# A change to a kernel

A Trainium2 kernel in raw Bass. Each change is traced through the code before it is run; then its result is given, and at the end why.

## The inputs

From the reference program:

~~~python
kernel_name = 'mk_flamingo_gated_d1_seqx_r2_573eb0'
~~~

The reference program's inputs, by name, type and shape:

~~~text
x: float32 [16, 512, 1024]
ctx_2048: float32 [16, 512, 1024]
g_xattn: float32 [1]
g_ffn: float32 [1]
L0_xattn_ssm_kernel: float32 [64, 1024]
L0_xattn_D: float32 [64]
L0_ffn_gate_w: float32 [1024, 7]
L0_ffn_expert_bias: float32 [7]
L0_ffn_shared_w1: float32 [1, 1024, 1024]
L0_ffn_shared_w2: float32 [1, 512, 1024]
L0_ffn_routed_w1: float32 [7, 1024, 1024]
L0_ffn_routed_w2: float32 [7, 512, 1024]
~~~

## The kernel

This version passes the check below. Parts that the changes do not touch are left out, as marked.

~~~python
import math
import numpy as np
import concourse.bass as bass
from concourse import mybir
from contextlib import ExitStack
F32 = mybir.dt.float32
F32R = mybir.dt.float32r
I32 = mybir.dt.int32
ALU = mybir.AluOpType
ACT = mybir.ActivationFunctionType
AX = mybir.AxisListType
P = 128
BANK = 512
HD = 8
PAIRS = HD * (HD + 1) // 2
EPS = 1e-5
LN = slice(0, 2)
PAD = 1152
class Pool:
    def __init__(self, nc, ctx, tag):
        self.nc, self.ctx, self.tag = nc, ctx, tag
    def sb(self, name, shape, dt=F32):
        return self.ctx.enter_context(self.nc.sbuf_tensor(f"{self.tag}_{name}", shape, dt))
    def ps(self, name, shape, dt=F32):
        return self.ctx.enter_context(self.nc.psum_tensor(f"{self.tag}_{name}", shape, dt))
    def sem(self, name):
        return self.ctx.enter_context(self.nc.semaphore(f"{self.tag}_{name}"))
def identity_steps(nc, pool, ident, made):
    nc.gpsimd.memset(ident[:, :], 0.0).then_inc(made, 1)
    pool.wait_ge(made, 1)
    nc.gpsimd.affine_select(out=ident[:, :], in_=ident[:, :], compare_op=ALU.not_equal, fill=1.0,
                            base=0, pattern=[[-1, P]], channel_multiplier=1).then_inc(made, 1)
def prepare_filters(nc, ssm_kernel, D, filt_hi, filt_lo, z_d, out):
    H, L = ssm_kernel.shape
    T = z_d.shape[0] - P
    with ExitStack() as ctx:
# ... lines 37 to 41 left out
        zero = m.sb("zero", [P, L])
# ... lines 43 to 46 left out
        def _(sp):
            sp.wait_ge(cleared, 1)
            sp.dma_start(full[:, P - 1:P - 1 + L], ssm_kernel).then_inc(loaded, 16)
            sp.dma_start(d[:, :], D.rearrange("(h a) -> h a", a=1)).then_inc(loaded, 16)
            sp.wait_ge(zeroed, 1)
            sp.dma_start(z_d[T:T + P, :], zero[:, :]).then_inc(stored, 16)
            sp.dma_start(out[T:T + P, :], zero[:, :]).then_inc(stored, 16)
            sp.wait_ge(split, 1)
            sp.dma_start(filt_hi, hi[:, :].bitcast(F32)).then_inc(stored, 16)
            sp.dma_start(filt_lo, lo[:, :].bitcast(F32)).then_inc(stored, 16)
            sp.wait_ge(stored, 64)
        @block.vector
        def _(dve):
            nc.vector.memset(full[:, :], 0.0).then_inc(cleared, 1)
            nc.vector.memset(zero[:, :], 0.0).then_inc(zeroed, 1)
            dve.wait_ge(loaded, 32)
            nc.vector.tensor_tensor(full[:, P - 1:P], full[:, P - 1:P], d[:, :], ALU.add).then_inc(tapped, 1)
            dve.wait_ge(tapped, 1)
# ... lines 65 to 71 stand in the diff
    G = NT // 2
    E = gate_w.shape[1]
    NB = B // 2
# ... lines 75 to 81 stand in the diff
        return bass.AP(filt.tensor, 0, [[PAD, H], [1, P], [1, L]])
# ... lines 83 to 90 stand in the diff
        kv_hi = [m.sb(f"kv_hi{u}", [P, NT, B, PAIRS], F32R) for u in range(2)]
        kv_lo = [m.sb(f"kv_lo{u}", [P, NT, B, PAIRS], F32R) for u in range(2)]
        tz_hi = [m.sb(f"tz_hi{u}", [P, L], F32R) for u in range(2)]
        tz_lo = [m.sb(f"tz_lo{u}", [P, L], F32R) for u in range(2)]
# ... lines 95 to 153 stand in the diff
        def wait(eng, sem, value):
# ... lines 155 to 319 stand in the diff
                                        kv[:, :, :, :].rearrange("p t b i -> p (t b i)"),
                                        kv_hi[u][:, keys_of(half)].rearrange("p t b i -> p (t b i)").bitcast(F32),
# ... lines 322 to 328 stand in the diff
                for i in range(HD):
                    n = HD - i
                    last = nc.vector.tensor_tensor(prod[:, :, i:HD, i], ys[:, :, off[i]:off[i] + n],
                                                   qs[:, :, i:i + 1].to_broadcast([P, G * B, n]), ALU.mult)
                    if n > 1:
                        last = nc.vector.tensor_tensor(prod[:, :, i, i + 1:HD], ys[:, :, off[i] + 1:off[i] + n],
                                                       qs[:, :, i + 1:HD], ALU.mult)
# ... lines 336 to 357 stand in the diff
            dve.wait_ge(const, 48)
            def step(h, u, ahead, back, back2):
# ... lines 360 to 367 stand in the diff
                if ahead:
# ... lines 369 to 390 stand in the diff
                    wait(pe, y_set, NT * h + a - 1)
                    for c in range(a + 1):
                        for half in range(2):
                            acc = psY[a % 2][:, half, 0:NB * PAIRS]
                            d = (a - c) * P
                            hi = kv_hi[u][:, NT - 1 - c, half * NB:(half + 1) * NB, :].rearrange("p b i -> p (b i)")
                            lo = kv_lo[u][:, NT - 1 - c, half * NB:(half + 1) * NB, :].rearrange("p b i -> p (b i)")
                            nc.tensor.matmul(acc, tz_hi[u][:, d:d + P], hi, start=(c == 0), stop=False)
# ... lines 399 to 464 stand in the diff
    BIG = float(1 << 22)
    with ExitStack() as ctx:
        m = Pool(nc, ctx, "rte")
        raw = m.sb("raw", [P, H, E])
        aff = m.sb("aff", [P, E, H])
        rank = m.sb("rank", [P, E, H])
        cmp = m.sb("cmp", [P, E, H])
        score = m.sb("score", [P, E, H])
        over = m.sb("over", [P, E, H])
        ties = m.sb("ties", [P, E, H])
        scan = [m.sb(f"scan{u}", [P, E, H]) for u in range(2)]
        slot = m.sb("slot", [P, E, H])
        a = m.sb("a", [P, E, H])
# ... lines 478 to 490 left out
        base = m.sb("base", [P, E])
        room = m.sb("room", [P, E])
        ones = m.sb("ones", [P, P])
# ... lines 494 to 498 left out
        before = m.sb("before", [P, P])
# ... lines 500 to 505 left out
        psC = m.ps("psC", [P, E])
        psR = m.ps("psR", [P, E * H])
# ... lines 508 to 512 left out
        def _(sp):
            sp.dma_start(raw[:, :, :], logit_d).then_inc(loaded, 16)
        @block.gpsimd
        def _(pool):
            nc.gpsimd.iota(irow[:, :], [[0, P]], base=0, channel_multiplier=1).then_inc(numbered, 1)
            nc.gpsimd.iota(icol[:, :], [[1, P]], base=0, channel_multiplier=0).then_inc(numbered, 1)
            nc.gpsimd.iota(itok[:, :], [[HD, H]], base=0, channel_multiplier=1).then_inc(numbered, 1)
            nc.gpsimd.iota(iexp[:, :], [[slots, E]], base=0, channel_multiplier=0).then_inc(numbered, 1)
        @block.scalar
        def _(act):
            act.wait_ge(loaded, 16)
            nc.scalar.activation(aff[:, :, :], raw[:, :, :].rearrange("p h e -> p e h"), ACT.Exp,
                                 scale=-1.0).then_inc(negexp, 1)
        @block.tensor
        def _(pe):
            with pe.Fori(0, TALLIES) as i:
                pe.wait_ge(counted, i + 1)
                nc.tensor.matmul(psC[:, :], ones[:, :], count[:, :], start=True, stop=True).then_inc(tallied, 1)
            pe.wait_ge(counted, TALLIES + 1)
            nc.tensor.matmul(psC[:, :], ones[:, :], count[:, :], start=True, stop=True).then_inc(tallied, 1)
            for n, what in enumerate((ties, slot)):
# ... lines 534 to 541 left out
        def _(dve):
            done = [0]
            def link(ins):
                done[0] += 1
                ins.then_inc(dch, 1)
                dve.wait_ge(dch, done[0])
            v = nc.vector
            dve.wait_ge(numbered, 4)
            v.memset(ones[:, :], 1.0)
# ... lines 551 to 585 left out
            with dve.Fori(0, TALLIES) as i:
                def step(ins, n):
                    ins.then_inc(dch, 1)
                    dve.wait_ge(dch, i * STEPS + (linked + n))
# ... lines 590 to 592 left out
                v.tensor_reduce(count[:, :], cmp[:, :, :], AX.X, ALU.add).then_inc(counted, 1)
# ... lines 594 to 603 left out
            v.tensor_reduce(count[:, :], over[:, :, :], AX.X, ALU.add).then_inc(counted, 1)
            dve.wait_ge(tallied, TALLIES + 1)
            link(v.tensor_scalar(room[:, :], psC[:, :], -1.0, float(capacity), ALU.mult, ALU.add))
            def earlier(what, n):
# ... lines 608 to 614 left out
                v.tensor_tensor(scan[0][:, :, :], scan[0][:, :, :], what[:, :, :], ALU.subtract).then_inc(counted, 1)
# ... lines 616 to 653 left out
def experts(nc, zT_d, z_d, slot_of, pay, list_d, g_ffn, shared_w1, shared_w2, routed_w1, routed_w2, out,
            slots, H):
    D, F2 = shared_w1.shape[1:]
    F = F2 // 2
    E = routed_w1.shape[0]
    C, FC = D // P, F // P
    GE = 5
    M = slots // (2 * GE)
    TILES = E * 2 * GE
    GS = H // 2
    HALF = D // 2
    B = P // HD
    T = B * H * HD
    assert slots == 2 * GE * M and M <= P and HALF <= BANK and GS % 2 == 0 and GS >= 6 and E % 2 == 1
    o_rows = out[0:T, :].rearrange("(b h j) l -> h b j l", b=B, j=HD)
    with ExitStack() as ctx:
# ... lines 670 to 685 left out
        ident = m.sb("ident", [P, P])
        g = m.sb("g", [P, 1])
        tg = m.sb("tg", [P, 1])
        lists = m.sb("lists", [M, TILES, 2], I32)
        scale = m.sb("scale", [M, TILES])
# ... lines 691 to 696 left out
        psT = m.ps("psT", [P, 2, BANK])
# ... lines 698 to 706 left out
        z_turned = m.sem("z_turned")
# ... lines 708 to 714 left out
        res_in = [m.sem(f"res_in{t}") for t in range(2)]
# ... lines 716 to 727 left out
        def wait(eng, sem, value):
            if not (isinstance(value, int) and value <= 0):
                eng.wait_ge(sem, value)
# ... lines 731 to 751 left out
        def _(sp):
# ... lines 753 to 765 left out
            def residual(k):
                for t in range(2):
                    wait(sp, stored[t], 16 * k)
                    sp.dma_start(y[t][:, :], o_rows[2 * k + t]).then_inc(res_in[t], 16)
# ... lines 770 to 773 left out
            sp.dma_start(g[:, :], g_ffn.rearrange("(a e) -> a e", a=1).to_broadcast([P, 1])).then_inc(const, 16)
# ... lines 775 to 797 left out
        def _(pool):
            identity_steps(nc, pool, ident, made)
            nc.gpsimd.iota(lists[:, :, 0], [[0, TILES]], base=T, channel_multiplier=1).then_inc(list_made, 1)
            nc.gpsimd.memset(lists[:, :, 1], 0).then_inc(list_made, 1)
            pool.wait_ge(list_init, 16)
            def scatter_column(h):
                for n in range(2):
                    wait(pool, scattered[1 - n], h * 16 + 16 * n)
# ... lines 806 to 828 left out
            def scatter(k):
                r = k - GS
                for t in range(2):
# ... lines 832 to 835 left out
                    nc.gpsimd.indirect_dma_start(out, bass.IndirectOffsetOnAxis(add_i[t][:, 0:1], 0),
                                                 y[t][0:M, :], None, compute_op=ALU.add).then_inc(added, 16)
# ... lines 838 to 852 left out
        def _(act):
            act.wait_ge(const, 16)
            nc.scalar.activation(tg[:, :], g[:, :], ACT.Tanh).then_inc(gate, 1)
            def w1_high(n):
                act.wait_ge(w1_in, 16 * (n + 1))
                for c in range(C):
                    nc.scalar.activation(w1h[:, c, :], raw1[:, c, :], ACT.Copy).then_inc(w1h_set, 1)
            def w2_high(n, c, k):
                if c == 0:
                    act.wait_ge(w2_in, 16 * (n + 1))
                    wait(act, down, 4 * k)
                nc.scalar.activation(w2h[:, c, :], raw2[:, c, :], ACT.Copy).then_inc(w2h_set, 1)
            def split(k, u, t, kind):
                w = width(kind)
                wait(act, up, FC * (k - 1))
                if kind == "shared":
                    act.wait_ge(z_in[t], 16 * (k + 1))
                    nc.scalar.activation(zh[u][:, :, t * w:(t + 1) * w],
                                         zin[t][:, :].rearrange("p (c n) -> p c n", c=C), ACT.Copy).then_inc(zh_set, 1)
                else:
                    act.wait_ge(z_turned, 2 * (k - GS) + (t + 1))
                    nc.scalar.activation(zh[u][:, :, t * w:(t + 1) * w].rearrange("p (b c) n -> p b c n", b=2),
                                         psT[:, :, 0:C // 2 * w].rearrange("p b (c n) -> p b c n", n=w),
                                         ACT.Copy).then_inc(zh_set, 1)
            def swish(k, j, w):
                act.wait_ge(up, FC * k + (j + 1))
                wait(act, gated, FC * k + (j - 1))
                nc.scalar.activation(act_s[j % 2][:, 0:2 * w], ps1[j % 2][:, 1, 0:2 * w], ACT.Silu).then_inc(silu, 1)
            def high(k, u, j, w):
                act.wait_ge(gated, FC * k + (j + 1))
                wait(act, down, 4 * (k - 1))
                nc.scalar.activation(hh[u][:, j, 0:2 * w], hid[j % 2][:, 0:2 * w], ACT.Copy).then_inc(hh_set, 1)
# ... lines 885 to 919 left out
        def _(dve):
            def w1_low(n, c):
                dve.wait_ge(w1h_set, C * n + (c + 1))
                nc.vector.tensor_tensor(w1l[:, c, :], raw1[:, c, :], w1h[:, c, :].bitcast(F32),
                                        ALU.subtract).then_inc(w1l_set, 1)
            def w2_low(n, c):
                dve.wait_ge(w2h_set, FC * n + (c + 1))
                nc.vector.tensor_tensor(w2l[:, c, :], raw2[:, c, :], w2h[:, c, :].bitcast(F32),
                                        ALU.subtract).then_inc(w2l_set, 1)
            def split(k, u, t, kind):
                w = width(kind)
                dve.wait_ge(zh_set, 2 * k + (t + 1))
                if kind == "shared":
                    nc.vector.tensor_tensor(zl[u][:, :, t * w:(t + 1) * w],
                                            zin[t][:, :].rearrange("p (c n) -> p c n", c=C),
                                            zh[u][:, :, t * w:(t + 1) * w].bitcast(F32),
                                            ALU.subtract).then_inc(zl_set, 1)
                else:
                    nc.vector.tensor_tensor(zl[u][:, :, t * w:(t + 1) * w].rearrange("p (b c) n -> p b c n", b=2),
                                            psT[:, :, 0:C // 2 * w].rearrange("p b (c n) -> p b c n", n=w),
                                            zh[u][:, :, t * w:(t + 1) * w].rearrange("p (b c) n -> p b c n", b=2).bitcast(F32),
                                            ALU.subtract).then_inc(zl_set, 1)
            def gate_up(k, j, w):
                dve.wait_ge(silu, FC * k + (j + 1))
                wait(dve, hl_set, FC * k + (j - 1))
                nc.vector.tensor_tensor(hid[j % 2][:, 0:2 * w], ps1[j % 2][:, 0, 0:2 * w],
                                        act_s[j % 2][:, 0:2 * w], ALU.mult).then_inc(gated, 1)
            def low(k, u, j, w):
                dve.wait_ge(hh_set, FC * k + (j + 1))
                nc.vector.tensor_tensor(hl[u][:, j, 0:2 * w], hid[j % 2][:, 0:2 * w],
                                        hh[u][:, j, 0:2 * w].bitcast(F32), ALU.subtract).then_inc(hl_set, 1)
            def result(k, t, half, kind):
                dve.wait_ge(down, 4 * k + (2 * t + half + 1))
                cols = slice(half * HALF, (half + 1) * HALF)
                if kind == "shared":
                    dve.wait_ge(res_in[t], 16 * k + 16)
                    nc.vector.scalar_tensor_tensor(out=y[t][:, cols], in0=ps2[t][:, half, 0:HALF], scalar=tg[:, 0:1],
                                                   in1=y[t][:, cols], op0=ALU.mult, op1=ALU.add).then_inc(y_set, 1)
                else:
                    r = k - GS
                    dve.wait_ge(y_free, 2 * r + (t + 1))
                    nc.vector.tensor_scalar(y[t][0:M, cols], ps2[t][0:M, half, 0:HALF],
                                            scale[:, bass.ds(2 * r + t, 1)], None, ALU.mult).then_inc(y_set, 1)
# ... lines 963 to 968 left out
            def group(k, u, n, i, kind, next_kind):
                w = width(kind)
                first = isinstance(i, int) and i == 0
# ... lines 972 to 981 left out
            def after_shared():
                results(GS - 1, "shared", 1, list(range(C // 2, C)))
                dve.wait_ge(list_in, 16)
                nc.vector.tensor_scalar(scale[:, :], lists[:, :, 1].bitcast(F32), tg[0:M, 0:1], None,
                                        ALU.mult).then_inc(scaled, 1)
                dve.wait_ge(scaled, 1)
            def after(n, k, u, last):
                results(k, "routed", n + 1, [] if last else list(range(C // 2, C)))
# ... lines 990 to 996 left out
        def _(pe):
            def turn(k, t):
# ... lines 999 to 1001 left out
                for c in range(C):
                    cc = c % (C // 2)
                    last = nc.tensor.transpose(psT[:, c // (C // 2), cc * M:(cc + 1) * M],
                                               zin[t][0:M, c * P:(c + 1) * P], ident[0:M, 0:M])
                last.then_inc(z_turned, 1)
            def first_product(k, u, j, w):
                wait(pe, gated, FC * k + (j - 1))
                for b in range(2):
                    acc = ps1[j % 2][:, b, 0:2 * w]
                    cols = slice(b * F + j * P, b * F + (j + 1) * P)
                    for c in range(C):
                        nc.tensor.matmul(acc, w1h[:, c, cols], zh[u][:, c, 0:2 * w], start=(c == 0), stop=False)
                        nc.tensor.matmul(acc, w1h[:, c, cols], zl[u][:, c, 0:2 * w], start=False, stop=False)
                        last = nc.tensor.matmul(acc, w1l[:, c, cols], zh[u][:, c, 0:2 * w],
                                                start=False, stop=(c == C - 1))
                last.then_inc(up, 1)
            def second_product(k, u, w):
                pe.wait_ge(hh_set, FC * k + FC)
                pe.wait_ge(hl_set, FC * k + FC)
                for t in range(2):
                    rows = slice(t * w, (t + 1) * w)
                    for half in range(2):
                        wait(pe, y_set, 4 * k - 4 + (2 * t + half + 1))
                        acc = ps2[t][0:w, half, 0:HALF]
                        cols = slice(half * HALF, (half + 1) * HALF)
                        for f in range(FC):
                            nc.tensor.matmul(acc, hh[u][:, f, rows], w2h[:, f, cols], start=(f == 0), stop=False)
                            nc.tensor.matmul(acc, hh[u][:, f, rows], w2l[:, f, cols], start=False, stop=False)
                            last = nc.tensor.matmul(acc, hl[u][:, f, rows], w2h[:, f, cols],
                                                    start=False, stop=(f == FC - 1))
                        last.then_inc(down, 1)
            def group(k, u, n, i, kind, next_kind):
                w = width(kind)
                if isinstance(i, int) and i == 0:
# ... lines 1036 to 1038 left out
                pe.wait_ge(zl_set, 2 * k + 2)
                for j in range(FC):
                    first_product(k, u, j, w)
                    if next_kind == "routed" and j % 2 == 0:
                        turn(k + 1, j // 2)
                if not (isinstance(i, int) and i == 0):
                    if i == 1:
                        pe.wait_ge(w2h_set, FC * n + FC)
                        pe.wait_ge(w2l_set, FC * n + FC)
                    second_product(k - 1, 1 - u, w)
            def after_shared():
                second_product(GS - 1, 1, P)
            def after(n, k, u, last):
# ... lines 1052 to 1058 stand in the diff
    capacity = max(1, T // E)
    slots = -(-capacity // 10) * 10
    def scratch(name, shape, dt=F32):
        return nc.dram_tensor(name, shape, dt).ap()
    filt_hi, filt_lo = scratch("filt_hi", (H, PAD)), scratch("filt_lo", (H, PAD))
    z_d = scratch("z_d", (T + P, L))
    zT_d = scratch("zT_d", (H, P, L // P, P))
# ... lines 1066 to 1092 stand in the diff
    return np.ascontiguousarray(r.results[0]["out_0"][:B * S].reshape(B, S, L))
~~~

## The check

Each version is built for the chip and then run in the instruction-level simulator with its race detector on. The run must end, and the outputs must be finite and agree with the reference within bounds. A version can fail by a data race, a semaphore race, a deadlock, NaN or inf, wrong values, a read of memory that it has not written, or a refusal by the build. The simulator fills memory that was never written with NaN and refuses most reads of bytes that still belong to an earlier tile.

## Change 1, to the kernel above

~~~diff
--- before.py
+++ after.py
@@ -65,7 +65,7 @@
             nc.vector.tensor_copy(hi[:, :], full[:, :]).then_inc(rounded, 1)
             dve.wait_ge(rounded, 1)
             nc.vector.tensor_tensor(lo[:, :], full[:, :], hi[:, :].bitcast(F32), ALU.subtract).then_inc(split, 1)
-def gated_conv(nc, x, ctx_rev, g_xattn, gate_w, expert_bias, filt_hi, filt_lo, z_d, zT_d, logit_d, out):
+def gated_conv(nc, x, xT, cT, g_xattn, gate_w, expert_bias, filt_hi, filt_lo, z_d, zT_d, logit_d, out):
     B, S, L = x.shape
     H = S // HD
     NT = L // P
@@ -75,7 +75,6 @@
     assert B * HD == P and H % 2 == 0 and H >= 6
     off = [sum(HD - r for r in range(i)) for i in range(HD)]
     x_rows = x.rearrange("b (h j) l -> h b j l", j=HD)
-    c_rows = ctx_rev.rearrange("b (h j) l -> h b j l", j=HD)
     z_rows = z_d[0:B * S, :].rearrange("(b h j) l -> h b j l", b=B, j=HD)
     o_rows = out[0:B * S, :].rearrange("(b h j) l -> h b j l", b=B, j=HD)
     def toeplitz(filt):
@@ -83,8 +82,7 @@
     t_hi, t_lo = toeplitz(filt_hi), toeplitz(filt_lo)
     with ExitStack() as ctx:
         m = Pool(nc, ctx, "att")
-        xq = m.sb("xq", [P, L])
-        cn = m.sb("cn", [P, L])
+        xn = m.sb("xn", [P, L])
         kT = m.sb("kT", [P, NT, B, HD])
         qT = [m.sb(f"qT{u}", [P, NT, B, HD]) for u in range(2)]
         kv = m.sb("kv", [P, G, B, PAIRS])
@@ -95,59 +93,60 @@
         y = [m.sb(f"y{u}", [P, NT, B, PAIRS]) for u in range(2)]
         prod = m.sb("prod", [P, G * B, HD, HD])
         oT = m.sb("oT", [P, NT, B * HD])
-        x1 = [m.sb(f"x1_{u}", [P, L]) for u in range(2)]
-        z = [m.sb(f"z{u}", [P, L]) for u in range(2)]
-        zT = m.sb("zT", [P, NT, P])
+        x1 = m.sb("x1", [P, L])
+        z = m.sb("z", [P, L])
+        zT = [m.sb(f"zT{u}", [P, NT, P]) for u in range(2)]
         ident = m.sb("ident", [P, P])
+        ones = m.sb("ones", [P, P])
         gw = m.sb("gw", [P, NT, E])
         bias = m.sb("bias", [P, E])
         g = m.sb("g", [P, 1])
         tg = m.sb("tg", [P, 1])
-        st = m.sb("st", [P, 2, 6])
-        mv = m.sb("mv", [P, 2])
-        rstd = m.sb("rstd", [P, 1])
-        st2 = m.sb("st2", [P, 2, 6])
-        mv2 = m.sb("mv2", [P, 2])
-        rstd2 = m.sb("rstd2", [P, 1])
         eps = m.sb("eps", [P, 1])
         minus_half = m.sb("minus_half", [P, 1])
         logit = m.sb("logit", [P, H, E])
+        stats = [m.sb(f"stats{k}", [P, 2, 6]) for k in range(2)]
+        mv = [m.sb(f"mv{k}", [P, 2]) for k in range(2)]
+        root = [m.sb(f"root{k}", [P, 2]) for k in range(2)]
+        diag = [m.sb(f"diag{k}", [P, 2, P]) for k in range(2)]
+        spread = [m.sb(f"spread{k}", [P, 2, P]) for k in range(2)]
+        minus = m.sb("minus", [P, 1])
         psY = [m.ps(f"psY{u}", [P, 2, BANK]) for u in range(2)]
-        psT = m.ps("psT", [P, NT * P])
         psO = m.ps("psO", [P, L])
+        psB = m.ps("psB", [P, 2, 2 * P])
+        psL = m.ps("psL", [P, E])
         const = m.sem("const")
         made = m.sem("made")
+        oned = m.sem("oned")
         gate = m.sem("gate")
         passed = m.sem("passed")
-        x_in, c_in = m.sem("x_in"), m.sem("c_in")
+        xn_in, kT_in, x1_in = m.sem("xn_in"), m.sem("kT_in"), m.sem("x1_in")
+        xT_in = [m.sem(f"xT_in{u}") for u in range(2)]
+        rT_in = [m.sem(f"rT_in{u}") for u in range(2)]
         tz_in = [m.sem(f"tz_in{u}") for u in range(2)]
-        res_in = [m.sem(f"res_in{u}") for u in range(2)]
-        z_out = [m.sem(f"z_out{u}") for u in range(2)]
-        x1_out = [m.sem(f"x1_out{u}") for u in range(2)]
-        zT_out = m.sem("zT_out")
-        l_out = m.sem("l_out")
-        c_turned = m.sem("c_turned")
-        q_turned = m.sem("q_turned")
-        z_turned = m.sem("z_turned")
+        z_out, x1_out, l_out = m.sem("z_out"), m.sem("x1_out"), m.sem("l_out")
+        zT_out = [m.sem(f"zT_out{u}") for u in range(2)]
         o_turned = m.sem("o_turned")
         y_done = m.sem("y_done")
         l_done = m.sem("l_done")
-        kT_set = m.sem("kT_set")
-        qT_set = m.sem("qT_set")
-        zT_set = m.sem("zT_set")
+        spread_done = [m.sem(f"spread_done{k}") for k in range(2)]
+        spread_set = [m.sem(f"spread_set{k}") for k in range(2)]
         y_set = m.sem("y_set")
         hi_set = m.sem("hi_set")
+        z_set = m.sem("z_set")
+        minus_set = m.sem("minus_set")
         kv_set = m.sem("kv_set")
+        rooted = [m.sem(f"rooted{k}") for k in range(2)]
+        q_set = m.sem("q_set")
+        zT_set = m.sem("zT_set")
         lo_set = m.sem("lo_set")
-        ln1 = m.sem("ln1")
-        ln2 = m.sem("ln2")
-        root1 = m.sem("root1")
-        root2 = m.sem("root2")
+        told = [m.sem(f"told{k}") for k in range(2)]
         multiplied = m.sem("multiplied")
         summed = m.sem("summed")
+        x1_set = m.sem("x1_set")
+        x1T_set = m.sem("x1T_set")
         l_set = m.sem("l_set")
-        LN1 = 4
-        LN2 = 5
+        ROOT = 5
         block = ctx.enter_context(nc.Block())
         def keys_of(half):
             return slice((1 - half) * G, (2 - half) * G)
@@ -155,165 +154,213 @@
             if not (isinstance(value, int) and value <= 0):
                 eng.wait_ge(sem, value)
         def steady(eng, step):
-            step(0, 0, True, False, False)
-            step(1, 1, True, True, False)
-            with eng.Fori(1, H // 2 - 1) as pair:
+            for h in range(4):
+                step(h, h % 2, True, h >= 1, h >= 2)
+            with eng.Fori(2, H // 2 - 1) as pair:
                 h = 2 * pair
                 step(h, 0, True, True, True)
                 step(h + 1, 1, True, True, True)
             step(H - 2, 0, True, True, True)
             step(H - 1, 1, False, True, True)
+        def uses(n, u):
+            return 8 * (n - u) + 16
         @block.sync
         def _(sp):
             sp.dma_start(gw[:, :, :], gate_w.rearrange("(c p) e -> p c e", p=P)).then_inc(const, 16)
             sp.dma_start(bias[:, :], expert_bias.rearrange("(a e) -> a e", a=1).to_broadcast([P, E])).then_inc(const, 16)
             sp.dma_start(g[:, :], g_xattn.rearrange("(a e) -> a e", a=1).to_broadcast([P, 1])).then_inc(const, 16)
-            def load_x(h):
-                wait(sp, q_turned, h)
-                sp.dma_start(xq[:, :], x_rows[h]).then_inc(x_in, 16)
-            def load_c(h):
-                wait(sp, c_turned, h)
-                sp.dma_start(cn[:, :], c_rows[h]).then_inc(c_in, 16)
+            def load_stats(h):
+                wait(sp, told[0], 3 * h - 1)
+                sp.dma_start(xn[:, :], x_rows[h]).then_inc(xn_in, 16)
+            def load_keys(h):
+                wait(sp, kv_set, 2 * h)
+                sp.dma_start(kT[:, :, :, :].rearrange("p t b i -> p t (b i)"), cT[h]).then_inc(kT_in, 16)
+            def load_queries(h, u):
+                wait(sp, multiplied, 2 * (h - 1))
+                sp.dma_start(qT[u][:, :, :, :].rearrange("p t b i -> p t (b i)"), xT[h]).then_inc(xT_in[u], 16)
             def load_filter(h, u):
                 wait(sp, y_done, NT * (h - 1))
                 sp.dma_start(tz_hi[u][:, :].bitcast(F32), t_hi[h]).then_inc(tz_in[u], 16)
                 sp.dma_start(tz_lo[u][:, :].bitcast(F32), t_lo[h]).then_inc(tz_in[u], 16)
-            load_c(0)
-            load_x(0)
+            def load_residual_T(h, u):
+                if not (isinstance(h, int) and h < 2):
+                    sp.wait_ge(zT_out[u], uses(h - 2, u))
+                    sp.wait_ge(l_done, h - 1)
+                sp.dma_start(zT[u][:, :, :], xT[h]).then_inc(rT_in[u], 16)
+            def load_residual(h):
+                wait(sp, x1_out, 16 * h)
+                wait(sp, z_set, h)
+                sp.dma_start(x1[:, :], x_rows[h]).then_inc(x1_in, 16)
+            def store_x1(h):
+                sp.wait_ge(x1_set, h + 1)
+                sp.dma_start(o_rows[h], x1[:, :]).then_inc(x1_out, 16)
+            def store_z(h):
+                sp.wait_ge(z_set, h + 1)
+                sp.dma_start(z_rows[h], z[:, :]).then_inc(z_out, 16)
+            def store_zT(h, u):
+                sp.wait_ge(zT_set, 2 * h + 2)
+                sp.dma_start(zT_d[h], zT[u][:, :, :]).then_inc(zT_out[u], 16)
+            load_keys(0)
             load_filter(0, 0)
-            load_c(1)
+            load_stats(0)
+            load_keys(1)
             def step(h, u, ahead, back, back2):
+                if back2:
+                    store_x1(h - 2)
                 if ahead:
-                    load_x(h + 1)
                     load_filter(h + 1, 1 - u)
+                load_queries(h, u)
+                if ahead:
+                    load_stats(h + 1)
+                if back:
+                    load_residual_T(h - 1, 1 - u)
                 if back2:
-                    sp.wait_ge(x1_out[u], 8 * (h - u))
-                sp.dma_start(x1[u][:, :], x_rows[h]).then_inc(res_in[u], 16)
-                if back2:
-                    sp.wait_ge(zT_set, h - 1)
-                    sp.dma_start(zT_d[h - 2], zT[:, :, :]).then_inc(zT_out, 16)
+                    store_zT(h - 2, u)
+                    store_z(h - 2)
+                if back:
+                    load_residual(h - 1)
                 if not (isinstance(h, int) and h >= H - 2):
-                    load_c(h + 2)
-                if back:
-                    sp.wait_ge(ln2, LN2 * h - (LN2 - 1))
-                    sp.dma_start(o_rows[h - 1], x1[1 - u][:, :]).then_inc(x1_out[1 - u], 16)
-                    sp.wait_ge(ln2, LN2 * h)
-                    sp.dma_start(z_rows[h - 1], z[1 - u][:, :]).then_inc(z_out[1 - u], 16)
+                    load_keys(h + 2)
             steady(sp, step)
-            sp.wait_ge(ln2, LN2 * H)
-            sp.dma_start(o_rows[H - 1], x1[1][:, :]).then_inc(x1_out[1], 16)
-            sp.dma_start(z_rows[H - 1], z[1][:, :]).then_inc(z_out[1], 16)
-            for h in (H - 2, H - 1):
-                sp.wait_ge(zT_set, h + 1)
-                sp.dma_start(zT_d[h], zT[:, :, :]).then_inc(zT_out, 16)
+            store_x1(H - 2)
+            load_residual_T(H - 1, 1)
+            store_zT(H - 2, 0)
+            store_z(H - 2)
+            load_residual(H - 1)
+            store_x1(H - 1)
+            store_zT(H - 1, 1)
+            store_z(H - 1)
             sp.wait_ge(l_set, H)
             sp.dma_start(logit_d, logit[:, :, :]).then_inc(l_out, 16)
             for u in range(2):
-                sp.wait_ge(x1_out[u], 8 * H)
-                sp.wait_ge(z_out[u], 8 * H)
-            sp.wait_ge(zT_out, 16 * H)
+                sp.wait_ge(zT_out[u], 8 * H)
+            sp.wait_ge(x1_out, 16 * H)
+            sp.wait_ge(z_out, 16 * H)
             sp.wait_ge(l_out, 16)
         @block.gpsimd
         def _(pool):
             identity_steps(nc, pool, ident, made)
             nc.gpsimd.memset(eps[:, :], EPS).then_inc(made, 1)
             nc.gpsimd.memset(minus_half[:, :], -0.5).then_inc(made, 1)
+            nc.gpsimd.memset(ones[:, :], 1.0).then_inc(oned, 1)
             pool.wait_ge(made, 4)
-            def root(var, r, done, value, sem, n):
-                pool.wait_ge(done, value)
-                nc.gpsimd.tensor_tensor(r[:, :], var, eps[:, :], ALU.add).then_inc(sem, 1)
-                pool.wait_ge(sem, 2 * n + 1)
-                nc.gpsimd.tensor_tensor(r[:, :], r[:, :], minus_half[:, :], ALU.pow).then_inc(sem, 1)
-            def pairs(h, halves):
-                pool.wait_ge(kT_set, h + 1)
-                for half in halves:
-                    wait(pool, lo_set, 2 * h + half)
-                    wait(pool, hi_set, 2 * h + half)
-                    ks = kT[:, keys_of(half)].rearrange("p t b i -> p (t b) i")
-                    dst = kv[:, :, :, :].rearrange("p t b i -> p (t b) i")
-                    for i in range(HD):
-                        last = nc.gpsimd.tensor_tensor(dst[:, :, off[i]:off[i] + HD - i], ks[:, :, i:HD],
-                                                       ks[:, :, i:i + 1].to_broadcast([P, G * B, HD - i]), ALU.mult)
-                    last.then_inc(kv_set, 1)
-            pairs(0, [0])
-            root(mv[:, 1:2], rstd, ln1, LN1 - 1, root1, 0)
-            pairs(0, [1])
+            def roots(k, h):
+                def link(ins, n):
+                    ins.then_inc(rooted[k], 1)
+                    pool.wait_ge(rooted[k], ROOT * h + n)
+                pool.wait_ge(told[k], 3 * h + 3)
+                wait(pool, spread_done[k], h)
+                if k == 1:
+                    wait(pool, z_set, h)
+                link(nc.gpsimd.tensor_tensor(root[k][:, 0:1], mv[k][:, 1:2], eps[:, :], ALU.add), 1)
+                link(nc.gpsimd.tensor_tensor(root[k][:, 0:1], root[k][:, 0:1], minus_half[:, :], ALU.pow), 2)
+                link(nc.gpsimd.tensor_tensor(root[k][:, 1:2], mv[k][:, 0:1], root[k][:, 0:1], ALU.mult), 3)
+                for n in range(2):
+                    nc.gpsimd.tensor_scalar(diag[k][:, n, :], ident[:, :], root[k][:, n:n + 1], None,
+                                            ALU.mult).then_inc(rooted[k], 1)
+            def pairs(h, half):
+                pool.wait_ge(kT_in, 16 * h + 16)
+                wait(pool, lo_set, 2 * h + half)
+                wait(pool, hi_set, 2 * h + half)
+                ks = kT[:, keys_of(half)].rearrange("p t b i -> p (t b) i")
+                dst = kv[:, :, :, :].rearrange("p t b i -> p (t b) i")
+                for i in range(HD):
+                    last = nc.gpsimd.tensor_tensor(dst[:, :, off[i]:off[i] + HD - i], ks[:, :, i:HD],
+                                                   ks[:, :, i:i + 1].to_broadcast([P, G * B, HD - i]), ALU.mult)
+                last.then_inc(kv_set, 1)
+            def normalise(t, k, done, h):
+                pool.wait_ge(spread_set[k], h + 1)
+                for n, op in enumerate((ALU.mult, ALU.subtract)):
+                    nc.gpsimd.tensor_tensor(t, t, spread[k][:, n:n + 1, :].to_broadcast([P, NT, P]), op).then_inc(done, 1)
+                    pool.wait_ge(done, 2 * h + (n + 1))
+            def queries(h, u):
+                pool.wait_ge(xT_in[u], uses(h, u))
+                normalise(qT[u][:, :, :, :].rearrange("p t b i -> p t (b i)"), 0, q_set, h)
+            def z_turned(h, u):
+                pool.wait_ge(x1T_set, h + 1)
+                normalise(zT[u][:, :, :], 1, zT_set, h)
+            roots(0, 0)
+            pairs(0, 0)
+            pairs(0, 1)
             def step(h, u, ahead, back, back2):
+                if back2:
+                    roots(1, h - 2)
                 if ahead:
-                    pairs(h + 1, [0])
-                    root(mv[:, 1:2], rstd, ln1, LN1 * (h + 2) - 1, root1, h + 1)
-                    pairs(h + 1, [1])
-                if back:
-                    root(mv2[:, 1:2], rstd2, ln2, LN2 * h - 1, root2, h - 1)
+                    pairs(h + 1, 0)
+                if back2:
+                    z_turned(h - 2, u)
+                if ahead:
+                    pairs(h + 1, 1)
+                queries(h, u)
+                if ahead:
+                    roots(0, h + 1)
             steady(pool, step)
-            root(mv2[:, 1:2], rstd2, ln2, LN2 * H - 1, root2, H - 1)
+            for h in (H - 2, H - 1):
+                roots(1, h)
+                z_turned(h, h % 2)
         @block.scalar
         def _(act):
             act.wait_ge(const, 48)
             nc.scalar.activation(tg[:, :], g[:, :], ACT.Tanh).then_inc(gate, 1)
-            def keys(h):
-                act.wait_ge(c_turned, h + 1)
-                wait(act, kv_set, 2 * h)
-                nc.scalar.activation(kT[:, :, :, :].rearrange("p t b i -> p (t b i)"), psT[:, :], ACT.Copy).then_inc(kT_set, 1)
-            def queries(h, u):
-                act.wait_ge(q_turned, h + 1)
-                wait(act, multiplied, 2 * (h - 1))
-                nc.scalar.activation(qT[u][:, :, :, :].rearrange("p t b i -> p (t b i)"), psT[:, :], ACT.Copy).then_inc(qT_set, 1)
+            def spread_out(k, h):
+                act.wait_ge(spread_done[k], h + 1)
+                if k == 0:
+                    wait(act, q_set, 2 * h)
+                else:
+                    wait(act, zT_set, 2 * h)
+                nc.scalar.activation(spread[k][:, :, :], psB[:, k, :].rearrange("p (n r) -> p n r", n=2),
+                                     ACT.Copy).then_inc(spread_set[k], 1)
+            def normal(h):
+                act.wait_ge(rooted[1], ROOT * h + 3)
+                nc.scalar.activation(minus[:, :], root[1][:, 1:2], ACT.Copy, scale=-1.0).then_inc(minus_set, 1)
+                act.wait_ge(minus_set, h + 1)
+                wait(act, z_out, 16 * h)
+                nc.scalar.activation(z[:, :], x1[:, :], ACT.Identity, bias=minus[:, 0:1],
+                                     scale=root[1][:, 0:1]).then_inc(z_set, 1)
             def high(h, u, half):
                 act.wait_ge(kv_set, 2 * h + half + 1)
                 wait(act, y_done, NT * (h - 1))
                 nc.scalar.activation(kv_hi[u][:, keys_of(half)].rearrange("p t b i -> p (t b i)"),
                                      kv[:, :, :, :].rearrange("p t b i -> p (t b i)"), ACT.Copy).then_inc(hi_set, 1)
-            def z_turn(h):
-                act.wait_ge(z_turned, h + 1)
-                wait(act, l_done, h)
-                wait(act, zT_out, 16 * h)
-                nc.scalar.activation(zT[:, :, :].rearrange("p t n -> p (t n)"), psT[:, :], ACT.Copy).then_inc(zT_set, 1)
             def conv_out(h, u, a):
                 act.wait_ge(y_done, NT * h + a + 1)
                 if a == 0:
                     wait(act, multiplied, 2 * (h - 1))
                 nc.scalar.activation(y[u][:, a].rearrange("p (c b) i -> p c (b i)", c=2),
                                      psY[a % 2][:, :, 0:NB * PAIRS], ACT.Copy).then_inc(y_set, 1)
-            keys(0)
             high(0, 0, 0)
             high(0, 0, 1)
-            queries(0, 0)
             def step(h, u, ahead, back, back2):
-                if ahead:
-                    keys(h + 1)
                 for a in range(3):
                     conv_out(h, u, a)
-                if back2:
-                    z_turn(h - 2)
                 if ahead:
                     high(h + 1, 1 - u, 0)
+                if back2:
+                    normal(h - 2)
+                    spread_out(1, h - 2)
                 conv_out(h, u, 3)
+                spread_out(0, h)
+                conv_out(h, u, 4)
                 if ahead:
                     high(h + 1, 1 - u, 1)
-                for a in range(4, NT - 1):
+                for a in range(5, NT):
                     conv_out(h, u, a)
-                if ahead:
-                    queries(h + 1, 1 - u)
-                conv_out(h, u, NT - 1)
             steady(act, step)
-            z_turn(H - 2)
-            z_turn(H - 1)
+            for h in (H - 2, H - 1):
+                normal(h)
+                spread_out(1, h)
         @block.vector
         def _(dve):
-            def norm(src, stats, mean_var, r, dst, done, base, root):
+            def tell(k, h, src):
+                wait(dve, rooted[k], ROOT * h - (ROOT - 3))
                 for c in range(2):
-                    last = nc.vector.bn_stats(stats[:, c, :], src[:, c * (L // 2):(c + 1) * (L // 2)])
-                    last.then_inc(done, 1)
-                dve.wait_ge(done, base + 2)
+                    nc.vector.bn_stats(stats[k][:, c, :], src[:, c * (L // 2):(c + 1) * (L // 2)]).then_inc(told[k], 1)
+                dve.wait_ge(told[k], 3 * h + 2)
                 dve.sem_inc(passed, 1)
-                nc.vector.bn_aggr(mean_var[:, :], stats[:, :, :].rearrange("p a b -> p (a b)")).then_inc(done, 1)
-                dve.wait_ge(*root)
-                nc.vector.tensor_scalar(dst[:, :], src[:, :], mean_var[:, 0:1], r[:, 0:1],
-                                        ALU.subtract, ALU.mult).then_inc(done, 1)
-            def query_norm(h):
-                dve.wait_ge(x_in, 16 * (h + 1))
-                norm(xq, st, mv, rstd, xq, ln1, LN1 * h, (root1, 2 * h + 2))
+                nc.vector.bn_aggr(mv[k][:, :], stats[k][:, :, :].rearrange("p a b -> p (a b)")).then_inc(told[k], 1)
+            def tell_x(h):
+                dve.wait_ge(xn_in, 16 * h + 16)
+                tell(0, h, xn)
             def low(h, u, half):
                 dve.wait_ge(hi_set, 2 * h + half + 1)
                 nc.vector.tensor_tensor(kv_lo[u][:, keys_of(half)].rearrange("p t b i -> p (t b i)"),
@@ -322,7 +369,7 @@
                                         ALU.subtract).then_inc(lo_set, 1)
             def combine(h, u, half):
                 dve.wait_ge(y_set, NT * h + G * (half + 1))
-                dve.wait_ge(qT_set, h + 1)
+                dve.wait_ge(q_set, 2 * h + 2)
                 wait(dve, summed, 2 * h + half)
                 ys = y[u][:, half * G:(half + 1) * G].rearrange("p t b i -> p (t b) i")
                 qs = qT[u][:, half * G:(half + 1) * G].rearrange("p t b i -> p (t b) i")
@@ -336,22 +383,26 @@
                 last.then_inc(multiplied, 1)
                 dve.wait_ge(multiplied, 2 * h + half + 1)
                 wait(dve, o_turned, h)
+                wait(dve, x1T_set, h)
                 nc.vector.tensor_reduce(oT[:, half * G:(half + 1) * G, :].rearrange("p t (b j) -> p (t b) j", j=HD),
                                         prod[:, :, :, :], AX.X, ALU.add).then_inc(summed, 1)
-            def residual(h, u, sem_turn):
+            def residual(h, u):
+                dve.wait_ge(summed, 2 * h + 2)
+                dve.wait_ge(rT_in[u], uses(h, u))
+                nc.vector.scalar_tensor_tensor(out=zT[u][:, :, :].rearrange("p t n -> p (t n)"),
+                                               in0=oT[:, :, :].rearrange("p t n -> p (t n)"), scalar=tg[:, 0:1],
+                                               in1=zT[u][:, :, :].rearrange("p t n -> p (t n)"),
+                                               op0=ALU.mult, op1=ALU.add).then_inc(x1T_set, 1)
                 dve.wait_ge(o_turned, h + 1)
-                dve.wait_ge(res_in[u], sem_turn)
-                nc.vector.scalar_tensor_tensor(out=x1[u][:, :], in0=psO[:, :], scalar=tg[:, 0:1], in1=x1[u][:, :],
-                                               op0=ALU.mult, op1=ALU.add).then_inc(ln2, 1)
-                dve.wait_ge(ln2, LN2 * h + 1)
-                if not (isinstance(h, int) and h < 2):
-                    dve.wait_ge(z_out[u], sem_turn - 16)
-                    dve.wait_ge(z_turned, h - 1)
-                norm(x1[u], st2, mv2, rstd2, z[u], ln2, LN2 * h + 1, (root2, 2 * h + 2))
+                dve.wait_ge(x1_in, 16 * h + 16)
+                nc.vector.scalar_tensor_tensor(out=x1[:, :], in0=psO[:, :], scalar=tg[:, 0:1], in1=x1[:, :],
+                                               op0=ALU.mult, op1=ALU.add).then_inc(x1_set, 1)
+                dve.wait_ge(x1_set, h + 1)
+                tell(1, h, x1)
             def logits(h):
                 dve.wait_ge(l_done, h + 1)
-                nc.vector.tensor_tensor(logit[:, h, :], psO[:, 0:E], bias[:, :], ALU.add).then_inc(l_set, 1)
-            query_norm(0)
+                nc.vector.tensor_tensor(logit[:, h, :], psL[:, 0:E], bias[:, :], ALU.add).then_inc(l_set, 1)
+            tell_x(0)
             low(0, 0, 0)
             low(0, 0, 1)
             dve.wait_ge(gate, 1)
@@ -360,8 +411,6 @@
                 if back:
                     combine(h - 1, 1 - u, 0)
                 if ahead:
-                    query_norm(h + 1)
-                if ahead:
                     low(h + 1, 1 - u, 0)
                 if back:
                     combine(h - 1, 1 - u, 1)
@@ -369,22 +418,24 @@
                     low(h + 1, 1 - u, 1)
                 if back2:
                     logits(h - 2)
+                if ahead:
+                    tell_x(h + 1)
                 if back:
-                    residual(h - 1, 1 - u, 8 * (h + u) if not isinstance(h, int) else 16 * ((h - 1) // 2 + 1))
+                    residual(h - 1, 1 - u)
             steady(dve, step)
             combine(H - 1, 1, 0)
             combine(H - 1, 1, 1)
             logits(H - 2)
-            residual(H - 1, 1, 8 * H)
+            residual(H - 1, 1)
             logits(H - 1)
         @block.tensor
         def _(pe):
-            def conv(h, u, tiles, first_use):
+            def conv(h, u, tiles):
                 for a in tiles:
                     if a == 0:
                         pe.wait_ge(hi_set, 2 * h + 1)
                         pe.wait_ge(lo_set, 2 * h + 1)
-                        pe.wait_ge(tz_in[u], first_use)
+                        pe.wait_ge(tz_in[u], 2 * uses(h, u))
                     if a == G:
                         pe.wait_ge(hi_set, 2 * h + 2)
                         pe.wait_ge(lo_set, 2 * h + 2)
@@ -399,66 +450,46 @@
                             nc.tensor.matmul(acc, tz_hi[u][:, d:d + P], lo, start=False, stop=False)
                             last = nc.tensor.matmul(acc, tz_lo[u][:, d:d + P], hi, start=False, stop=(c == a))
                     last.then_inc(y_done, 1)
-            def turn_all(dst, src):
-                for t in range(NT):
-                    last = nc.tensor.transpose(dst[:, t * P:(t + 1) * P], src[:, t * P:(t + 1) * P], ident[:, :])
-                return last
-            def turn_c(h):
-                pe.wait_ge(c_in, 16 * (h + 1))
-                wait(pe, qT_set, h)
-                turn_all(psT, cn).then_inc(c_turned, 1)
-            def turn_q(h):
-                pe.wait_ge(ln1, LN1 * (h + 1))
-                pe.wait_ge(kT_set, h + 1)
-                if not (isinstance(h, int) and h < 3):
-                    pe.wait_ge(zT_set, h - 2)
-                turn_all(psT, xq).then_inc(q_turned, 1)
-            def turn_z(h, zu, k_uses, q_uses):
-                pe.wait_ge(ln2, LN2 * (h + 1))
-                pe.wait_ge(kT_set, k_uses)
-                pe.wait_ge(qT_set, q_uses)
-                wait(pe, zT_set, h)
-                turn_all(psT, z[zu]).then_inc(z_turned, 1)
+            def spread_in(k, h, other=0):
+                pe.wait_ge(rooted[k], ROOT * h + ROOT)
+                wait(pe, spread_set[k], h)
+                wait(pe, spread_set[1 - k], h - 1 if k == 0 else other)
+                nc.tensor.matmul(psB[:, k, :], ones[:, :], diag[k][:, :, :].rearrange("p n r -> p (n r)"),
+                                 start=True, stop=True).then_inc(spread_done[k], 1)
             def turn_o(h):
                 pe.wait_ge(summed, 2 * (h + 1))
-                wait(pe, l_set, h)
-                wait(pe, ln2, LN2 * (h - 1) + 1)
+                wait(pe, x1_set, h)
                 for t in range(NT):
                     last = nc.tensor.transpose(psO[:, t * P:(t + 1) * P], oT[:, t, :], ident[:, :])
                 last.then_inc(o_turned, 1)
-            def logits(h):
-                pe.wait_ge(zT_set, h + 1)
-                pe.wait_ge(ln2, LN2 * h + 1)
+            def logits(h, u):
+                pe.wait_ge(zT_set, 2 * h + 2)
                 wait(pe, l_set, h)
                 for t in range(NT):
-                    last = nc.tensor.matmul(psO[:, 0:E], zT[:, t, :], gw[:, t, :], start=(t == 0), stop=(t == NT - 1))
+                    last = nc.tensor.matmul(psL[:, 0:E], zT[u][:, t, :], gw[:, t, :], start=(t == 0), stop=(t == NT - 1))
                 last.then_inc(l_done, 1)
             pe.wait_ge(made, 2)
+            pe.wait_ge(oned, 1)
             pe.wait_ge(const, 48)
-            turn_c(0)
-            turn_q(0)
             def step(h, u, ahead, back, back2):
-                uses = 32 * (h // 2 + 1) if isinstance(h, int) else 16 * (h - u) + 32
-                if ahead:
-                    turn_c(h + 1)
-                conv(h, u, range(0, 3), uses)
+                conv(h, u, range(0, 3))
                 if back2:
-                    turn_z(h - 2, u, h + 2 if ahead else h + 1, h + 1)
-                conv(h, u, range(3, 5), uses)
+                    spread_in(1, h - 2, h)
+                conv(h, u, range(3, 4))
+                spread_in(0, h)
+                conv(h, u, range(4, 6))
                 if back2:
-                    logits(h - 2)
-                conv(h, u, range(5, NT - 1), uses)
-                if ahead:
-                    turn_q(h + 1)
+                    logits(h - 2, u)
+                conv(h, u, range(6, NT - 1))
                 if back:
                     turn_o(h - 1)
-                conv(h, u, range(NT - 1, NT), uses)
+                conv(h, u, range(NT - 1, NT))
             steady(pe, step)
-            turn_z(H - 2, 0, H, H)
-            logits(H - 2)
+            spread_in(1, H - 2, H)
+            logits(H - 2, 0)
             turn_o(H - 1)
-            turn_z(H - 1, 1, H, H)
-            logits(H - 1)
+            spread_in(1, H - 1, H)
+            logits(H - 1, 1)
 def route(nc, logit_d, slot_of, pay, capacity, slots, H):
     E = logit_d.shape[2]
     S = H * HD
@@ -1052,7 +1083,7 @@
                 second_product(k, u, M)
             pe.wait_ge(made, 2)
             schedule(pe, group, after_shared, after)
-def build(nc, x, ctx_rev, g_xattn, g_ffn, ssm_kernel, D, gate_w, expert_bias, shared_w1, shared_w2,
+def build(nc, x, xT, cT, g_xattn, g_ffn, ssm_kernel, D, gate_w, expert_bias, shared_w1, shared_w2,
           routed_w1, routed_w2, out):
     B, S, L = x.shape
     H, T, E = S // HD, B * S, gate_w.shape[1]
@@ -1066,27 +1097,30 @@
     logit_d = scratch("logit_d", (P, H, E))
     list_d = scratch("list_d", (E * slots + P, 2), I32)
     prepare_filters(nc, ssm_kernel, D, filt_hi, filt_lo, z_d, out)
-    gated_conv(nc, x, ctx_rev, g_xattn, gate_w, expert_bias, filt_hi, filt_lo, z_d, zT_d, logit_d, out)
+    gated_conv(nc, x, xT, cT, g_xattn, gate_w, expert_bias, filt_hi, filt_lo, z_d, zT_d, logit_d, out)
     with (nc.sbuf_tensor("slot_of", [P, H, 2], I32) as slot_of,
           nc.sbuf_tensor("pay", [P, H, 2, 2], I32) as pay):
         route(nc, logit_d, slot_of, pay, capacity, slots, H)
         experts(nc, zT_d, z_d, slot_of, pay, list_d, g_ffn, shared_w1, shared_w2, routed_w1, routed_w2,
                 out, slots, H)
-_INS = ["x", "ctx_2048", "g_xattn", "g_ffn", "L0_xattn_ssm_kernel", "L0_xattn_D", "L0_ffn_gate_w",
+_INS = ["x", "xT", "cT", "g_xattn", "g_ffn", "L0_xattn_ssm_kernel", "L0_xattn_D", "L0_ffn_gate_w",
         "L0_ffn_expert_bias", "L0_ffn_shared_w1", "L0_ffn_shared_w2", "L0_ffn_routed_w1", "L0_ffn_routed_w2"]
+def head_tiles(a):
+    B, S, L = a.shape
+    return a.reshape(B, S // HD, HD, L // P, P).transpose(1, 4, 3, 0, 2).reshape(S // HD, P, L // P, B * HD)
 def kernel(**inputs):
     import concourse.bacc as bacc
     from concourse.bass_utils import run_bass_kernel_spmd
     nc = bacc.Bacc("TRN2", target_bir_lowering=False, num_devices=1)
+    laid = {name: np.asarray(a) for name, a in inputs.items()}
+    laid["xT"] = head_tiles(laid["x"])
+    laid["cT"] = head_tiles(laid["ctx_2048"][:, :, ::-1])
     arrays, args = {}, []
     for name in _INS:
-        a = np.asarray(inputs[name])
-        if name == "ctx_2048":
-            a = a[:, :, ::-1]
-        a = np.ascontiguousarray(a)
+        a = np.ascontiguousarray(laid[name])
         arrays[f"in_{name}"] = a
         args.append(nc.dram_tensor(f"in_{name}", a.shape, mybir.dt.from_np(a.dtype), kind="ExternalInput").ap())
-    B, S, L = inputs["x"].shape
+    B, S, L = laid["x"].shape
     out = nc.dram_tensor("out_0", (B * S + P, L), F32, kind="ExternalOutput").ap()
     build(nc, *args, out)
     r = run_bass_kernel_spmd(nc, [arrays], core_ids=[0])
~~~

### Trace

1. Hunks in order.
 - Signatures: `ctx_rev` becomes `xT, cT`; `c_rows` goes.
 - SBUF: `xq`, `cn` become `xn`; `x1`, `z` become single; `zT` becomes double; `mv` becomes a pair; `ones`, `stats`, `root`, `diag`, `spread`, `minus` are new.
 - PSUM: `psT` goes; `psB` [P,2,256] and `psL` [P,E] come.
 - Semaphores: per-k `told`, `rooted`, `spread_done`, `spread_set`; also `xn_in`, `kT_in`, `x1_in`, `xT_in[u]`, `rT_in[u]`, `zT_out[u]`, `q_set`, `z_set`, `x1_set`, `x1T_set`, `minus_set`, `oned`; `ROOT = 5`.
 - `steady` peels four steps; every engine's body is reordered.
 - Host: `head_tiles` builds `xT` and `cT`.

2. Sizes. `PAD = 1152` fits L = 1024, so NT = 8, G = 4, B = 16, NB = 8. PSUM in bytes: psY 2 x 4096, psO 4096, psB 2048, psL at 14336. That is eight banks, each tensor starting on its own bank. In SBUF the row buffers fall from 28 KiB to 20 KiB, and the additions (`ones` 512, `diag` 2048, `spread` 2048, small ones) are less than the 8 KiB freed. Space closes.

3. Layout. `a.reshape(B, S // HD, HD, L // P, P).transpose(1, 4, 3, 0, 2)` gives (H, P, NT, B, HD), so `cT[h][p, t, (b j)]` is the row (b, j) at column t*128+p. That is what the removed transpose put in `kT`. The key reversal stays, as `[:, :, ::-1]`. The DMA shapes [P, NT, 128] agree on both sides.

4. Arithmetic of the spread. `diag[k][:, n, :]` is ident times `root[:, n]`; `ones.T @ diag` gives, on every partition, row value r at column r. n=0 is rstd and n=1 is mean*rstd. `normalise` multiplies, then subtracts: x*rstd - mean*rstd, the same norm as before. In row form, `minus` = -mean*rstd and Identity computes `x1*rstd + minus`. The matmul is 256 fp32 columns, within a bank. GpSimd touches only SBUF here; the one reader of psB is ScalarE.

5. Could ScalarE read one half of `psB` while TensorE writes the other half of that bank? The Trainium skill's PSUM page says different engines on the same bank and quadrant collide even on disjoint columns. For k=0 at h the wait is `spread_set[1] >= h - 1`; the latest k=1 product is h-2, whose copy makes the count h-1. For k=1 at h-2 it is `spread_set[0] >= h`; the latest k=0 product is h-1, count h. At h=2: 1 and 2. At the tail, `spread_in(1, H - 2, H)` and `spread_in(1, H - 1, H)` wait for H, and own-k waits give H-2 and H-1. Each product is a lone start/stop group, so cleared bits lose nothing. Closed.

6. `rooted` counts. Three links and two diag steps make five per h. The first link of h+1 waits 5h+6, reachable only with all six increments. `tell` waits `ROOT*h - 2` = 5(h-1)+3, after both reads of `mv`. `roots` waits `spread_done[k] >= h`, so `diag` is free; for k=1 it also waits `z_set >= h`, so ScalarE has finished with `root[1]`, and with `minus` through the later `rooted` wait. `told` runs 2 then 3 per h; `load_stats` waits 3(h-1)+2, both statistics of `xn`. No wait can be met by a different set.

7. DMA semaphores. `uses(n,u)` = 8(n-u)+16: 16 at n=u, 32 two heads later, 8H at n=H-1, u=1. `qT[u]` is reloaded after `multiplied >= 2(h-1)`, both halves of h-2. `kT` is reloaded after `kv_set >= 2h`. `zT[u]` is reloaded after `zT_out[u]` of h-2 and `l_done >= h-1`, so logits(h-2) has read it. `x1` is reloaded after `x1_out >= 16h` and `z_set >= h`, and z_set follows the statistics through told and rooted. `z` is rewritten after `z_out >= 16h`. Each of these loads' predecessors was consumed before it was issued, so none of their sums mixes flights.

8. Does `spread` get overwritten while in use? ScalarE waits `q_set >= 2h` or `zT_set >= 2h`: both operations of h-1. `oT` is now read by DVE for x1T and by PE; `combine` waits `o_turned >= h` and `x1T_set >= h` before writing. `psO` is rewritten after `x1_set >= h`; `psL` after `l_set >= h`. Closed.

9. Start-up. SP loads keys 0, filter 0, stats 0. DVE `tell_x(0)` brings told[0] to 3, the pool makes rooted[0]=5 and then kv_set 1; ScalarE high and DVE low let `pairs(0, 1)` give kv_set 2, releasing load_keys(1). In step 0 `pairs(1, 1)` needs hi_set and lo_set 3, which follow conv_out 0..2; `spread_in(0, 0)` has rooted 5; queries(0) gets spread_set 1; `roots(0, 1)` gets told 6 from tell_x(1).

10. Is there a cycle at h=2, the first `back2` step? SP store_x1(0) needs x1_set 1; residual(0) ends DVE step 1 with x1_in 16 and rT_in 16 from SP step 1 and turn_o(0) from PE step 1. Pool roots(1,0) sees told[1]=3. pairs(3,0) needs keys 3, released by kv_set 6. PE spread_in(1,0) follows conv 0..2. ScalarE does high(3,0), normal(0), spread_out(1,0); pool z_turned(0) makes zT_set 2; PE logits(0) and SP store_zT(0) go on. `load_stats(3)` stands before those stores, and load_residual(1) has x1_out 16 and z_set 1. High(3,1) follows pairs(3,1), which follows z_turned(0). No cycle.

11. Middle and tail. At h=4, u=0, `load_residual_T(3, 1)` waits zT_out[1] >= uses(1,1)=16 and l_done >= 2, both from step 3. At step H-1 no ahead work is issued; keys H-1 came from the loop step H-3. Afterwards SP issues store_x1(H-2), the residual_T load of H-1, the stores of H-2, then load_residual(H-1). PE runs spread_in, logits(H-2), turn_o(H-1); DVE runs both combines, logits(H-2), residual(H-1). Each needs only earlier items, and final totals 8H and 16H match the issue counts.

12. First writes. `ones` is covered by `oned`, `ident` by `made`, `tg` by `gate`. `minus` is waited through `minus_set`; `diag` and `spread` are written in full before their reads.

13. Weighing: the riskiest new access is the shared `psB` bank, closed by `wait(pe, spread_set[1 - k], h - 1 if k == 0 else other)`. Residual risk lies in a builder rule, such as a Copy with a scale, or in a near tie in the routing after rounding. The forecast is a pass.

Verdict before the run: it passes the check (chance of passing: 84 in 100).

### Result

The version passed the check.

## Why change 1 passed

A near version failed with a data race:

~~~text
PsumBankConflict: PSUM bank conflict (core 0): Activation READ(att_psB) and the earlier PE WRITE(att_psB) both use PSUM bank 6, partitions 0-31, and nothing orders them: the earlier instruction is PE instruction #504 and engine Activation is only synchronized with PE instructions through #479.
Prior Instruction I-2488 :  PE Matmult wait:S[att_spread_set0]>=2 out=[dt.float32@att_psB_set:[[512, 128], [1, 256]]] in=[dt.float32@att_diag0_set:[[256, 128], [1, 256]], dt.float32@att_ones_set:[[128, 128], [1, 128]]] start_tensor_calc=True stop_tensor_calc=True tile_size=(128, 128) tile_position=(0, 0)  update:S[att_spread_done0]++1
[cut]
~~~

From that version to this one:

~~~diff
--- before.py
+++ after.py
@@ -451,7 +451,8 @@
                             last = nc.tensor.matmul(acc, tz_lo[u][:, d:d + P], hi, start=False, stop=(c == a))
                     last.then_inc(y_done, 1)
-            def spread_in(k, h):
+            def spread_in(k, h, other=0):
                 pe.wait_ge(rooted[k], ROOT * h + ROOT)
                 wait(pe, spread_set[k], h)
+                wait(pe, spread_set[1 - k], h - 1 if k == 0 else other)
                 nc.tensor.matmul(psB[:, k, :], ones[:, :], diag[k][:, :, :].rearrange("p n r -> p (n r)"),
                                  start=True, stop=True).then_inc(spread_done[k], 1)
@@ -474,5 +475,5 @@
                 conv(h, u, range(0, 3))
                 if back2:
-                    spread_in(1, h - 2)
+                    spread_in(1, h - 2, h)
                 conv(h, u, range(3, 4))
                 spread_in(0, h)
@@ -485,8 +486,8 @@
                 conv(h, u, range(NT - 1, NT))
             steady(pe, step)
-            spread_in(1, H - 2)
+            spread_in(1, H - 2, H)
             logits(H - 2, 0)
             turn_o(H - 1)
-            spread_in(1, H - 1)
+            spread_in(1, H - 1, H)
             logits(H - 1, 1)
 def route(nc, logit_d, slot_of, pay, capacity, slots, H):
~~~

The new tensor `psB` is `[P, 2, 2 * P]` in fp32: 2 x 256 x 4 = 2048 bytes, exactly one bank. Half 0 serves the query norm and half 1 the second norm, so a matmul into one half can meet ScalarE's copy out of the other. The Trainium skill's PSUM page says two engines on one bank and quadrant collide even on disjoint columns.

The line that keeps it right is `wait(pe, spread_set[1 - k], h - 1 if k == 0 else other)`. It makes TensorE wait until ScalarE has copied out the latest product of the other half: h-1 copies before `spread_in(0, h)`, h copies before `spread_in(1, h - 2, h)`, H at both tail calls.

The near version waited only on its own half, `wait(pe, spread_set[k], h)`. Its message shows a k=0 matmul with `wait:S[att_spread_set0]>=2`, so h=2, writing half 0 while an Activation read of `att_psB` uses the same bank 6 and nothing orders them. The reader is likely `spread_out(1, 0)`: in step 2 ScalarE runs it before `spread_out(0, h)`, and its `spread_done[1]` wait is met by `spread_in(1, 0)`, which TensorE issues one conv tile before the flagged matmul. The bank rule comes from the message and the skill page alike; the counts come from the code.

On a chip. No chip run of this version is shown, and a pass in the simulator leaves that open.

The trace in hindsight. The forecast was right. Step 5 decided it: it asked about the shared bank and checked the counts 1 and 2 at h=2 and H-2, H-1, H at the end, which agree with the code.

Step 2's "8 KiB freed" holds: `xq`, `cn`, two `x1`, two `z`, one `zT` are 28 KiB against `xn`, `x1`, `z`, two `zT` at 20 KiB, a difference of 8 KiB, and `diag` and `spread` are pairs of 2 x 1024 bytes, 2048 each, as the step says.

The pass settles step 13's doubts on a `Copy` with a scale and on routing near ties for this check. No deciding step rested on left-out lines.

To carry over. When two products of different phases share one PSUM bank, check that each matmul waits for the other half's reader on another engine, not only for its own half's.
